# A change to a kernel

A Trainium2 kernel in Tile for eight cores. Each change is traced through the code before it is run; then its result is given, and at the end why.

## The inputs

From the reference program:

~~~python
kernel_name = 'mk_xattn_ffn_d1_seqx_r4_c6ec25'
~~~

The reference program's inputs, by name, type and shape, before any split over the cores:

~~~text
x: bfloat16 [16, 128, 256]
ctx_1024: bfloat16 [16, 128, 256]
L0_xattn_wqg: bfloat16 [256]
L0_xattn_bqg: bfloat16 [256]
L0_xattn_wkg: bfloat16 [256]
L0_xattn_bkg: bfloat16 [256]
L0_xattn_wvg: bfloat16 [256]
L0_xattn_bvg: bfloat16 [256]
L0_xattn_wql: bfloat16 [256]
L0_xattn_bql: bfloat16 [256]
L0_xattn_wkl: bfloat16 [256]
L0_xattn_bkl: bfloat16 [256]
L0_xattn_wvl: bfloat16 [256]
L0_xattn_bvl: bfloat16 [256]
L0_xattn_wp: bfloat16 [256]
L0_xattn_bp: bfloat16 [256]
L0_ffn_gate_w: bfloat16 [256, 8]
L0_ffn_w1: bfloat16 [8, 256, 1024]
L0_ffn_b1: bfloat16 [8, 1024]
L0_ffn_w2: bfloat16 [8, 1024, 256]
L0_ffn_b2: bfloat16 [8, 256]
~~~

## The kernel

This version passes the check below.

~~~python
from contextlib import ExitStack
import concourse.bass as bass
import concourse.tile as tile
from concourse import mybir
from concourse.libnrt import PhysicalAddress, get_dma_mask_from_physical, logical_to_physical_core_id
BF = mybir.dt.bfloat16
F16 = mybir.dt.float16
F32 = mybir.dt.float32
I32 = mybir.dt.int32
ALU = mybir.AluOpType
ACTF = mybir.ActivationFunctionType
AX = mybir.AxisListType
ET = mybir.EngineType
def input_shard_spec():
    ax = ("core_a", "core_b", "hbm")
    return {
        "x": (ax, None, None),
        "ctx_1024": (ax, None, None),
        "L0_ffn_w1": (None, None, "hbm"),
        "L0_ffn_b1": (None, "hbm"),
        "L0_ffn_w2": (None, "hbm", None),
    }
def kernel(tc, ins, outs):
    nc = tc.nc
    P = 128
    NW = (5, 2, 6, 8, 6, 10)
    x, ctx, out = ins["x"], ins["ctx_1024"], outs[0]
    L = lambda n: ins["L0_xattn_" + n]
    row = lambda ap: ap[:].unsqueeze(0)
    V, A, G, T, S = nc.vector, nc.scalar, nc.gpsimd, nc.tensor, nc.sync
    with (
        tc.sbuf_pool(name="const", bufs=1) as cp,
        tc.sbuf_pool(name="wk", bufs=1) as wp,
        tc.sbuf_pool(name="wgt", bufs=1) as wg,
        tc.sbuf_pool(name="hp", bufs=2) as hp,
        tc.psum_pool(name="po_", bufs=2) as pp,
        tc.manual_schedule(engines={ET.PE, ET.Activation, ET.DVE, ET.Pool, ET.SP}),
        ExitStack() as late,
    ):
        early = ExitStack()
        pa = early.enter_context(tc.psum_pool(name="pa", bufs=3))
        ph = early.enter_context(tc.psum_pool(name="ph", bufs=3))
        def bank(shape, dt, name, pool=None):
            pool = pool or pa
            return pool.tile(shape, dt, name=name, tag="bank")
        xs = wp.tile([P, 2, 256], BF, name="xs")
        cs = wp.tile([P, 2, 256], BF, name="cs")
        wq = cp.tile([P, 2, 256], BF, name="wq")
        krow = cp.tile([P, 2, 2, 256], BF, name="krow")
        brow = cp.tile([P, 2, 256], BF, name="brow")
        vv = cp.tile([5, 256], BF, name="vv")
        wpr = cp.tile([1, 256], BF, name="wpr")
        gw = cp.tile([P, 2, 8], BF, name="gw")
        b1r = cp.tile([P, 128], BF, name="b1r")
        b2r = cp.tile([8, 256], BF, name="b2r")
        w1t = [wg.tile([P, 2, 512], BF, name=f"w1_{e}") for e in range(8)]
        w2t = [wg.tile([P, 4, 256], BF, name=f"w2_{e}") for e in range(8)]
        def load_w(i):
            e = i // 2
            if i % 2 == 0:
                S.dma_start(out=w1t[e][:], in_=ins["L0_ffn_w1"][e, :, :].rearrange("(k p) f -> p k f", p=P))
            else:
                S.dma_start(out=w2t[e][:], in_=ins["L0_ffn_w2"][e, :, :].rearrange("(t p) d -> p t d", p=P))
        vrow = lambda i: vv[i:i + 1, :]
        A.preload_act_table_set("natural_log_exp_and_others")
        S.dma_start(out=xs[:], in_=x[:, :, :].rearrange("b n c -> n b c"))
        A.dma_start(out=cs[:], in_=ctx[:, :, :].rearrange("b n c -> n b c"))
        bro = lambda n: row(L(n)).to_broadcast([P, 256])
        S.dma_start(out=krow[:, 0, 0, :], in_=bro("wkg"))
        A.dma_start(out=wq[:, 0, :], in_=bro("wqg"))
        S.dma_start(out=krow[:, 0, 1, :], in_=bro("wkl"))
        A.dma_start(out=wq[:, 1, :], in_=bro("wql"))
        S.dma_start(out=gw[:], in_=ins["L0_ffn_gate_w"][:, :].rearrange("(k p) e -> p k e", p=P))
        S.dma_start(out=wpr[:], in_=row(L("wp")))
        S.dma_start(out=vrow(0), in_=row(L("bp")))
        ident = cp.tile([P, P], BF, name="ident")
        V.memset(ident[:], 0.0)
        V.memset(b1r[:], 0.0)
        G.affine_select(out=ident[:], in_=ident[:], compare_op=ALU.not_equal, fill=1.0, base=0, pattern=[[-1, P]], channel_multiplier=1)
        for i, n in ((0, "bqg"), (1, "bql")):
            G.dma_start(out=brow[:, i, :], in_=bro(n))
        for i, n in ((0, "bkg"), (1, "bkl")):
            G.dma_start(out=krow[:, 1, i, :], in_=bro(n))
        for i, n in ((2, "wvl"), (4, "bvl")):
            G.dma_start(out=vrow(i), in_=row(L(n)))
        load_w(0)
        for i, n in ((1, "wvg"), (3, "bvg")):
            S.dma_start(out=vrow(i), in_=row(L(n)))
        for i in range(1, 3):
            load_w(i)
        S.dma_start(out=b1r[0:32, :], in_=ins["L0_ffn_b1"][:, :].rearrange("e (t f) -> (e t) f", f=128))
        load_w(3)
        load_w(4)
        S.dma_start(out=b2r[:], in_=ins["L0_ffn_b2"][:, :])
        for i in range(5, 10):
            load_w(i)
        tri = cp.tile([P, P], BF, name="tri")
        ones = cp.tile([P, P], BF, name="ones")
        tie = cp.tile([1, 2, 8], BF, name="tie")
        epsc = cp.tile([P, 1], F32, name="epsc")
        aTb = [wp.tile([P, 4, P], BF, name=f"aTb{b}") for b in range(2)]
        V.memset(ones[:], 1.0)
        step1 = cp.tile([P, 18], F32, name="step1")
        mskp = cp.tile([P, 2, 9], BF, name="mskp")
        msk = mskp[:, :, 0:8]
        V.memset(mskp[:], 0.0)
        V.memset(step1[:], 1.0)
        V.memset(step1[:, 8:9], 0.0)
        mcs = cp.tile([P, 19], BF, name="mcs")
        V.memset(mcs[:, 0:1], 0.0)
        V.memset(epsc[:], 1e-5)
        ci = wp.tile([1, 19], I32, name="ci")
        for i, c in enumerate((1, 2, 256)):
            V.memset(ci[0:1, i:i + 1], c)
        least = cp.tile([1, 2, 8], F32, name="least")
        V.memset(least[0:1, 0, :], 1.0)
        V.memset(least[0:1, 1, :], 0.0)
        cx = wp.tile([1, 16], I32, name="cx")
        gz = cp.tile([P, 2, 2, 2, 8], BF, name="gz")
        V.memset(gz[:], 0.0)
        for b in range(2):
            V.memset(aTb[b][:], 0.0)
        ctp = bank([P, 2, 2, 128], BF, "ctp")
        xtp = bank([P, 2, 2, 128], BF, "xtp")
        warm = [bank([P, 4, 128], F32, "warm0")]
        def keep_warm(n, wide=False):
            for _ in range(n):
                if wide:
                    T.matmul(warm[-1][:], lhsT=ones[:], rhs=ones[:].unsqueeze(1).to_broadcast([P, 4, 128]), start=True, stop=True)
                else:
                    T.matmul(warm[-1][:, 0, :], lhsT=ones[:], rhs=ones[:], start=True, stop=True)
        keep_warm(NW[0], True)
        yT = wp.tile([P, 2, 768], BF, name="yT")
        yP = wp.tile([P, 2, 768], BF, name="yP")
        yr = wp.tile([P, 2, 512], BF, name="yr")
        xo = wp.tile([P, 2, 768], BF, name="xo")
        xr = wp.tile([P, 2, 768], BF, name="xr")
        yl = [wp.tile([P, 2, 256], BF, name=f"yl{i}") for i in range(7)]
        y7 = wp.tile([P, 2, 768], BF, name="y7")
        for t in yl[0:4]:
            V.memset(t[:], 0.0)
        for t in yl[4:6]:
            A.copy(out=t[:], in_=aTb[0][:].rearrange("p (k a) n -> p k (a n)", k=2))
        st = wp.tile([P, 2, 6], F32, name="st")
        mv = wp.tile([P, 2, 2], F32, name="mv")
        rs = wp.tile([P, 2], F32, name="rs")
        q0 = wp.tile([P, 2, 256], BF, name="q0")
        qq = wp.tile([P, 2, 2, 256], BF, name="qq")
        kk = [wp.tile([P, 2, 256], BF, name=f"kk{b}") for b in range(2)]
        gmean = cp.tile([P, 8], F32, name="gmean")
        gwc = cp.tile([P, 2, 8], F32, name="gwc")
        wp2 = cp.tile([P, 2], F32, name="wp2")
        xT = wp.tile([P, 2, 2, 128], BF, name="xT")
        cT = wp.tile([P, 2, 2, 128], BF, name="cT")
        colp = bank([P, 12], F32, "colp", ph)
        for b in range(2):
            V.bn_stats(out=st[:, b, :], in_=xs[:, b, :])
            V.bn_aggr(out=mv[:, b, :], in_=st[:, b, :])
            A.activation(out=rs[:, b:b + 1], in_=mv[:, b, 1:2], func=ACTF.Ln, bias=epsc[:], scale=1.0)
            A.activation(out=rs[:, b:b + 1], in_=rs[:, b:b + 1], func=ACTF.Exp, scale=-0.5)
        def mk_kk(eng, b, g):
            eng.tensor_tensor(out=kk[b][:, g, :], in0=cs[:, b, :], in1=krow[:, 0, g, :], op=ALU.mult)
        def mk_q0(b):
            V.tensor_scalar(out=q0[:, b, :], in0=xs[:, b, :], scalar1=mv[:, b, 0:1], scalar2=rs[:, b:b + 1], op0=ALU.subtract, op1=ALU.mult)
        def mk_qq(b, g):
            V.tensor_tensor(out=qq[:, b, g, :], in0=q0[:, b, :], in1=wq[:, g, :], op=ALU.mult)
        mk_kk(G, 1, 0)
        mk_kk(V, 0, 0)
        mk_q0(0)
        mk_kk(V, 0, 1)
        mk_qq(0, 0)
        mk_qq(0, 1)
        mk_q0(1)
        mk_kk(V, 1, 1)
        mk_qq(1, 0)
        for h in range(2):
            for b in range(2):
                T.transpose(ctp[:, h, b, :], cs[:, b, h * 128:(h + 1) * 128], ident[:])
        for h in range(2):
            for b in range(2):
                T.transpose(xtp[:, h, b, :], xs[:, b, h * 128:(h + 1) * 128], ident[:])
        A.copy(out=cT[:], in_=ctp[:])
        A.copy(out=xT[:], in_=xtp[:])
        scs = [bank([P, 4, 64], F32, f"sc{b}", ph) for b in range(2)]
        begun = {}
        def sc_mm(b, bq, bk, gs=(0, 1), stop=False):
            for g in gs:
                for p in range(2):
                    for u in range(2):
                        c = p * 128 + u * 64
                        lt = brow[:, g, c:c + 64] if bq else qq[:, b, g, c:c + 64]
                        rt = krow[:, 1, g, c:c + 64] if bk else kk[b][:, g, c:c + 64]
                        T.matmul(scs[b][u * 64:(u + 1) * 64, g * 2 + p, :], lhsT=lt, rhs=rt, start=(b, u) not in begun, stop=(stop and g == 1 and p == 1), skip_group_check=True)
                        begun[b, u] = True
        mxs = [wp.tile([P, 2, 4], F32, name=f"mx{b}") for b in range(2)]
        def row_max(b):
            V.tensor_reduce(out=mxs[b][:, 0, :], in_=scs[b][:], axis=AX.X, op=ALU.max)
        def neg_max(b):
            V.tensor_scalar(out=mxs[b][:, 1, :], in0=mxs[b][:, 0, :], scalar1=-1.0 / 16.0, scalar2=None, op0=ALU.mult)
        a, c = (0,), (1,)
        keep_warm(NW[1])
        sc_mm(0, True, False)
        sc_mm(0, True, True, a)
        sc_mm(0, False, False, a)
        sc_mm(0, False, True, a)
        sc_mm(0, False, False, c)
        sc_mm(0, True, True, c)
        sc_mm(0, False, True, c, stop=True)
        row_max(0)
        mk_qq(1, 1)
        sc_mm(1, True, True)
        for h in range(2):
            T.matmul(colp[:, 8 + h:9 + h], lhsT=wpr[0:1, h * 128:(h + 1) * 128], rhs=ones[0:1, 0:1], start=True, stop=True)
        for k in range(2):
            T.matmul(colp[:, 0:8], lhsT=ones[:], rhs=gw[:, k, :], start=(k == 0), stop=(k == 1))
        sc_mm(1, True, False)
        for g in range(2):
            sc_mm(1, False, True, (g,))
            sc_mm(1, False, False, (g,), stop=True)
        colb = bank([P, 2, 6], BF, "colb", pp)
        b1c = cp.tile([P, 48], F32, name="b1c")
        for h in range(2):
            T.transpose(colb[:, h, 0:5], vv[:, h * 128:(h + 1) * 128], ident[0:5, 0:5])
        keep_warm(NW[2])
        neg_max(0)
        V.tensor_scalar(out=gmean[:], in0=colp[:, 0:8], scalar1=1.0 / 256.0, scalar2=None, op0=ALU.mult)
        V.tensor_scalar(out=wp2[:], in0=colp[:, 8:10], scalar1=2.0, scalar2=None, op0=ALU.mult)
        V.tensor_tensor(out=gwc[:], in0=gw[:], in1=gmean[:].unsqueeze(1).to_broadcast([P, 2, 8]), op=ALU.subtract)
        tiei = cp.tile([1, 2, 8], F32, name="tiei")
        G.iota(tiei[:], pattern=[[0, 2], [1, 8]], base=0, channel_multiplier=0, allow_small_or_imprecise_dtypes=True)
        G.tensor_scalar(out=tie[:], in0=tiei[:], scalar1=-1e-30, scalar2=None, op0=ALU.mult)
        gh = cp.tile([P, 2, 2, 8], BF, name="gh")
        gwp = cp.tile([P, 2, 8], F32, name="gwp")
        gph = cp.tile([P, 2, 2, 8], BF, name="gph")
        G.tensor_copy(out=gh[:, 0, :, :], in_=gwc[:])
        G.tensor_tensor(out=gh[:, 1, :, :], in0=gwc[:], in1=gh[:, 0, :, :], op=ALU.subtract)
        G.tensor_tensor(out=gwp[:], in0=gwc[:], in1=wp2[:].unsqueeze(2).to_broadcast([P, 2, 8]), op=ALU.mult)
        G.tensor_copy(out=gph[:, 0, :, :], in_=gwp[:])
        G.tensor_tensor(out=gph[:, 1, :, :], in0=gwp[:], in1=gph[:, 0, :, :], op=ALU.subtract)
        for u in range(2):
            G.tensor_copy(out=gz[u * 64:(u + 1) * 64, u, :, :, :], in_=gph[u * 64:(u + 1) * 64, :, :, :])
        w64 = cp.tile([P, 2, 2, 64], BF, name="w64")
        for p in range(2):
            V.tensor_scalar(out=w64[:, :, p, :], in0=ident[:].rearrange("k (u d) -> k u d", u=2), scalar1=wp2[:, p:p + 1], scalar2=None, op0=ALU.mult)
        vT = {(g, h): wp.tile([P, 2, 128], BF, name=f"vT{g}{h}") for g in range(2) for h in range(2)}
        exs = [wp.tile([P, 4, 64], F32, name=f"ex{b}") for b in range(2)]
        sms = [wp.tile([P, 4], F32, name=f"sm{b}") for b in range(2)]
        ats = [wp.tile([P, 4, 64], BF, name=f"at{b}") for b in range(2)]
        rcs = [wp.tile([P, 4], F32, name=f"r{b}") for b in range(2)]
        vcol = cp.tile([P, 2, 6], F32, name="vcol")
        bpc = cp.tile([P, 2], BF, name="bpc")
        def recip(b, js):
            V.reciprocal(out=rcs[b][:, js], in_=sms[b][:, js])
        def norm_a(b, js):
            V.tensor_tensor(out=ats[b][:, js, :], in0=exs[b][:, js, :], in1=rcs[b][:, js].unsqueeze(2).to_broadcast([P, 2, 64]), op=ALU.mult)
        ja, jb = slice(0, 2), slice(2, 4)
        def mk_vT(eng, g, h):
            eng.tensor_scalar(out=vT[g, h][:], in0=cT[:, h, :, :], scalar1=vcol[:, h, 1 + g:2 + g], scalar2=vcol[:, h, 3 + g:4 + g], op0=ALU.mult, op1=ALU.add)
        for j in range(4):
            A.activation(out=exs[0][:, j, :], in_=scs[0][:, j, :], func=ACTF.Exp, scale=1.0 / 16.0, bias=mxs[0][:, 1, j:j + 1], accum_out=sms[0][:, j:j + 1])
        row_max(1)
        V.tensor_copy(out=vcol[:, :, 0:5], in_=colb[:, :, 0:5])
        V.tensor_copy(out=bpc[:], in_=colb[:, :, 0])
        neg_max(1)
        for j in range(4):
            A.activation(out=exs[1][:, j, :], in_=scs[1][:, j, :], func=ACTF.Exp, scale=1.0 / 16.0, bias=mxs[1][:, 1, j:j + 1], accum_out=sms[1][:, j:j + 1])
        recip(0, ja)
        mk_vT(V, 0, 0)
        norm_a(0, ja)
        recip(0, jb)
        mk_vT(V, 1, 1)
        norm_a(0, jb)
        recip(1, ja)
        norm_a(1, ja)
        recip(1, jb)
        norm_a(1, jb)
        mk_vT(G, 0, 1)
        mk_vT(G, 1, 0)
        iotap1 = cp.tile([P, 512], F16, name="iotap1")
        G.affine_select(out=tri[:], in_=ones[:], compare_op=ALU.is_ge, fill=0.0, base=0, pattern=[[1, P]], channel_multiplier=-1)
        G.iota(iotap1[:], pattern=[[1, 512]], base=1, channel_multiplier=0, allow_small_or_imprecise_dtypes=True)
        for t in (xo, xr):
            G.memset(t[:, :, 512:768], 0.0)
        zps = bank([P, 2, 8], F32, "zps", ph)
        def z_pre():
            T.matmul(zps[:], lhsT=ones[0:1, :], rhs=tie[:], start=True, stop=False, skip_group_check=True)
            for b in range(2):
                for p in range(2):
                    for l in range(2):
                        T.matmul(zps[:, b, :], lhsT=xT[:, p, b, :], rhs=gh[:, l, p, :], start=False, stop=False, skip_group_check=True)
            for p in range(2):
                for l in range(2):
                    T.matmul(zps[:], lhsT=bpc[:, p:p + 1].to_broadcast([P, P]), rhs=gh[:, l, p, :].unsqueeze(1).to_broadcast([P, 2, 8]), start=False, stop=False, skip_group_check=True)
        pos = []
        def po_pre(b):
            po = bank([P, 256], F32, f"po{b}", pp)
            T.matmul(po[:], lhsT=ident[:], rhs=xs[:, b, :], start=True, stop=False, skip_group_check=True)
            T.matmul(po[:], lhsT=ones[0:1, :], rhs=vv[0:1, :], start=False, stop=False, skip_group_check=True)
            pos.append(po)
        po_pre(0)
        po_pre(1)
        z_pre()
        keep_warm(NW[3])
        wps, whi = [None] * 2, [None] * 2
        atps = [[None] * 2 for _ in range(2)]
        def w_mm(b):
            wps[b] = bank([P, 4, 2, 8], F32, f"wps{b}")
            for j in range(4):
                for u in range(2):
                    T.matmul(wps[b][u * 64:(u + 1) * 64, j, :, :], lhsT=ats[b][:, j, :], rhs=gz[:, u, :, j % 2, :], start=(j == 0), stop=(j == 3), skip_group_check=True)
        def tr_mm(b):
            atps[b] = [bank([P, 4, 64], F32, f"atp{b}{u}", (pa, ph)[b]) for u in range(2)]
            for j in range(4):
                for u in range(2):
                    sl = slice(u * 64, (u + 1) * 64)
                    T.matmul(atps[b][u][sl, j, :], lhsT=ats[b][:, j, :], rhs=w64[:, u, j % 2, :], start=True, stop=True)
        def a_ev(b):
            if b == 0:
                A.copy(out=aTb[b][0:64, :, 0:64], in_=atps[b][0][0:64, :, :])
            else:
                V.tensor_copy(out=aTb[b][0:64, :, 0:64], in_=atps[b][0][0:64, :, :])
            A.copy(out=aTb[b][64:128, :, 64:128], in_=atps[b][1][64:128, :, :])
        def w_ev(b):
            whi[b] = wp.tile([P, 4, 8], BF, name=f"whi{b}")
            with nc.allow_low_precision(reason="sum of two fp32, rounded once"):
                V.tensor_reduce(out=whi[b][:], in_=wps[b][:].rearrange("p j l e -> p j e l"), axis=AX.X, op=ALU.add)
        def z_mm(b):
            for j in range(4):
                g, p = j // 2, j % 2
                T.matmul(zps[:, b, :], lhsT=vT[g, p][:, b, :], rhs=whi[b][:, j, :], start=False, stop=(j == 3), skip_group_check=True)
        def po_mm(b):
            for p in range(2):
                for g in range(2):
                    T.matmul(pos[b][:, p * 128:(p + 1) * 128], lhsT=vT[g, p][:, b, :], rhs=aTb[b][:, g * 2 + p, :], start=False, stop=(p == 1 and g == 1), skip_group_check=True)
        m8 = wp.tile([P, 2, 8], F32, name="m8")
        st2 = wp.tile([P, 2, 6], F32, name="st2")
        mv2 = wp.tile([P, 2, 2], F32, name="mv2")
        rs2 = wp.tile([P, 2], F32, name="rs2")
        nmr = wp.tile([P, 2], F32, name="nmr")
        xn = wp.tile([P, 2, 256], BF, name="xn")
        tr_mm(0)
        w_mm(0)
        a_ev(0)
        w_ev(0)
        tr_mm(1)
        w_mm(1)
        po_mm(0)
        a_ev(1)
        w_ev(1)
        po_mm(1)
        z_mm(0)
        z_mm(1)
        cum = bank([P, 48], F32, "cum")
        gp = bank([P, 4, 8], F32, "gp")
        warm.append(bank([P, 4, 128], F32, "warm1"))
        groups = ((1,), (2,), (3,), (4,), (5,), (6,), (7,))
        slot = {r: (g, i) for g, rs_ in enumerate(groups) for i, r in enumerate(rs_)}
        mine = wp.tile([P, 2, 256], BF, name="mine")
        every = [wp.tile([P, len(rs_), 512], BF, name=f"every{g}") for g, rs_ in enumerate(groups)]
        with tc.collective(replica_groups=[list(range(8))], shared_outs=[xr[:], cx[:], yr[:]] + [t[:] for t in every], sems=4 + len(groups)) as cc:
            xsems, ysem, csem = cc.sems[0:2], cc.sems[2], cc.sems[3]
            def to_peer(sem, moves):
                for arm in tc.SwitchCoreId([ET.Pool], n=128):
                    me, peer = (logical_to_physical_core_id(arm.logical ^ i, arm.node_id_4, trn_type="TRN2") for i in (0, 1))
                    pa_ = PhysicalAddress.from_phys(peer, node_id=arm.node_id_4)
                    mask = get_dma_mask_from_physical(me, peer)
                    assert bin(mask).count("1") == 16
                    for dst, src in moves:
                        cc.remote_dma(dst, src, remote_sem=sem, pid=pa_.pnc, routing_id=pa_.rid, dma_engine_mask=mask)
            V.bn_stats(out=st2[:, 0, :], in_=pos[0][:])
            V.bn_aggr(out=mv2[:, 0, :], in_=st2[:, 0, :])
            T.matmul(cum[:, 0:32], lhsT=b1r[0:32, :], rhs=ident[0:32, 0:32], start=True, stop=False, skip_group_check=True)
            for k in range(2):
                T.matmul(cum[:, 32 + 8 * k:40 + 8 * k], lhsT=b2r[:, k * 128:(k + 1) * 128], rhs=ident[0:8, 0:8], start=False, stop=(k == 1), skip_group_check=True)
            def rstd(b):
                A.activation(out=rs2[:, b:b + 1], in_=mv2[:, b, 1:2], func=ACTF.Ln, bias=epsc[:], scale=1.0)
                A.activation(out=rs2[:, b:b + 1], in_=rs2[:, b:b + 1], func=ACTF.Exp, scale=-0.5)
            rstd(0)
            for b in range(2):
                V.max(out=m8[:, b, :], in_=zps[:, b, :])
            for b in range(2):
                V.tensor_scalar(out=mskp[:, b, 0:8], in0=zps[:, b, :], scalar1=m8[:, b, 1:2], scalar2=None, op0=ALU.is_ge)
            V.tensor_tensor_scan(out=mcs[:, 1:19], data0=step1[:], data1=mskp[:].rearrange("p b e -> p (b e)"), initial=0.0, op0=ALU.mult, op1=ALU.add)
            def norm_x(b):
                V.scalar_tensor_tensor(out=nmr[:, b:b + 1], in0=mv2[:, b, 0:1], scalar=-1.0, in1=rs2[:, b:b + 1], op0=ALU.mult, op1=ALU.mult)
                A.activation(out=xn[:, b, :], in_=pos[b][:], func=ACTF.Identity, scale=rs2[:, b:b + 1], bias=nmr[:, b:b + 1])
            norm_x(0)
            A.copy(out=b1c[:], in_=cum[:])
            V.bn_stats(out=st2[:, 1, :], in_=pos[1][:])
            keep_warm(NW[4])
            for b in range(2):
                T.matmul(gp[:, 1 + b, :], lhsT=tri[:], rhs=mskp[:, b, 0:8], start=(b == 0), stop=False, skip_group_check=True)
            T.matmul(gp[:, 2, :], lhsT=ones[:], rhs=mskp[:, 0, 0:8], start=False, stop=False, skip_group_check=True)
            for b in range(2):
                T.matmul(gp[:, 1:4, :], lhsT=ones[:], rhs=mcs[:, 9 * b:9 * b + 8].unsqueeze(1).to_broadcast([P, 3, 8]), start=False, stop=False, skip_group_check=True)
            for b in range(2):
                T.matmul(gp[:, 0, :], lhsT=ones[:], rhs=mskp[:, b, 0:8], start=False, stop=(b == 1), skip_group_check=True)
            keep_warm(NW[5])
            pm = wp.tile([P, 2, 8], F32, name="pm")
            V.tensor_tensor(out=pm[:], in0=gp[:, 1:3, :], in1=msk, op=ALU.mult)
            V.bn_aggr(out=mv2[:, 1, :], in_=st2[:, 1, :])
            rstd(1)
            G.memset(yl[6][:], 0.0)
            g8 = wp.tile([P, 2, 8], F32, name="g8")
            for b in range(2):
                V.max(out=g8[:, b, :], in_=pm[:, b, :])
            V.scalar_tensor_tensor(out=ci[0:1, 3:19].rearrange("p (a e) -> p a e", a=2), in0=gp[0:1, 0:4:3, :], scalar=512.0, in1=least[:], op0=ALU.min, op1=ALU.max)
            to_peer(csem, [(cx[:], ci[0:1, 3:19])])
            gate = wp.tile([1, 2, 8], I32, name="gate")
            S.dma_start(out=gate[:, 0, :], in_=ci[0:1, 11:19])
            load_w(10)
            load_w(11)
            pc = [[wp.tile([P, 512], BF, name=f"p{c}_{b}") for b in range(2)] for c in range(2)]
            for b in range(2):
                for c in range(2):
                    V.tensor_scalar(out=pc[c][b][:], in0=iotap1[:], scalar1=g8[:, b, c:c + 1], scalar2=None, op0=ALU.is_equal)
                    if (b, c) == (0, 0):
                        norm_x(1)
            A.preload_act_table(ACTF.Gelu)
            og = wp.tile([P, 2, 8], F32, name="og")
            s1 = wp.tile([P, 2], F32, name="s1")
            sg = wp.tile([P, 2], F32, name="sg")
            pb = wp.tile([P, 512], BF, name="pb")
            V.tensor_tensor(out=pb[:], in0=pc[0][1][:], in1=pc[1][1][:], op=ALU.add)
            for b in range(2):
                V.scalar_tensor_tensor(out=og[:, b, :], in0=zps[:, b, :], scalar=m8[:, b, 0:1], in1=pm[:, b, :], op0=ALU.is_ge, op1=ALU.mult)
            V.tensor_reduce(out=s1[:], in_=og[:], axis=AX.X, op=ALU.max)
            V.tensor_tensor(out=sg[:], in0=s1[:], in1=g8[:, :, 0], op=ALU.is_equal)
            cst, regs = {}, {0: {}, 1: {}}
            base = {0: 0, 1: 8}
            why = "counts of 256 tokens, each expert at most once per token"
            engs = (("pe", T, ET.PE), ("act", A, ET.Activation), ("dve", V, ET.DVE))
            def load_counts(own, key, eng, et):
                if key == "dve":
                    src = ci[0:1, 0:19] if own == 0 else cx[0:1, 0:16]
                    _, v = nc.values_load_multi_w_load_instructions(src, engines=[et], min_val=0, max_val=512, skip_runtime_bounds_check_because="clamped to 512")
                    offs[own, key], v = v[-8:], [nc.s_assert_within(i, 1, 256, skip_runtime_bounds_check_because=why) for i in v[:-8]]
                else:
                    src = ci[0:1, 0:11] if own == 0 else cx[0:1, 0:8]
                    _, v = nc.values_load_multi_w_load_instructions(src, engines=[et], min_val=1, max_val=256, skip_runtime_bounds_check_because=why)
                if own == 0:
                    cst[key], v = v[0:3], v[3:]
                r1, r2, r256 = cst[key]
                un = (r1, r1)
                shp = [[(r1, n), un if key == "pe" else (r256, r2), un, un] for n in v]
                sets = [(key, base[own], shp)]
                if key == "pe":
                    sets.append(("pe0", base[own] + 16, [[(0, n), un, un, un] for n in v]))
                if key == "act" or (key, own) == ("dve", 0):
                    sets.append((key + "1", base[own] + 16, [[(r1, n), un, un, un] for n in v]))
                for k, b0, sh in sets:
                    rg = regs[own][k] = [eng.shape_register(b0 + i) for i in range(8)]
                    for i in (0, 1):
                        eng.move_shape(rg[4 * i:4 * i + 4], sh[4 * i:4 * i + 4])
            offs = {}
            def load_offs(own, key, et):
                src = ci[0:1, 11:19] if own == 0 else cx[0:1, 8:16]
                _, v = nc.values_load_multi_w_load_instructions(src, engines=[et], min_val=0, max_val=512, skip_runtime_bounds_check_because="clamped to 512")
                offs[own, key] = v
            for i in (1, 2):
                load_counts(0, *engs[i])
            cc.wait_inc(csem, 16, acquire=[cx[:]])
            load_counts(1, *engs[1])
            dz = wp.tile([P, 2], F32, name="dz")
            G.tensor_tensor(out=dz[:], in0=m8[:, :, 0], in1=m8[:, :, 1], op=ALU.subtract)
            G.tensor_tensor(out=dz[:], in0=dz[:], in1=rs2[:], op=ALU.mult)
            G.memset(y7[:, :, 256:512], 0.0)
            G.tensor_scalar(out=sg[:], in0=sg[:], scalar1=2.0, scalar2=1.0, op0=ALU.mult, op1=ALU.subtract)
            th = wp.tile([P, 2], F32, name="th")
            wsl = wp.tile([P, 2, 2], F32, name="wsl")
            ths = wp.tile([P, 2], F32, name="ths")
            dg = [[wp.tile([P, P], BF, name=f"dg{c}{b}") for b in range(2)] for c in range(2)]
            hTs, pws, ys, xls = {}, {}, {}, {}
            NO = 2
            seq = [(0, e) for e in range(NO)] + [(1, e) for e in range(8)] + [(0, e) for e in range(NO, 8)]
            PL = NO + 7
            def prep(v):
                o, e = seq[v]
                if e == 0:
                    xls[v] = (xo, xr)[o]
                    return
                xls[v] = hp.tile([P, 2, 256], BF, name="xl", bufs=6)
                V.tensor_copy(out=xls[v][:], in_=(xo, xr)[o][:, :, bass.ds(offs[o, "dve"][e], 256)])
            def fc1(v):
                o, e = seq[v]
                hTs[v] = hp.tile([P, 4, 256], BF, name="hT", bufs=4)
                rp, ra = regs[o]["pe"][e], regs[o]["act"][e]
                for f2 in range(2):
                    hb = bank([P, 2, 256], F32, "hb", eps[f2])
                    for i in range(2):
                        f = 2 * f2 + i
                        c = e * 4 + f
                        if f2 == 0:
                            T.matmul(hb[:, i, :].shape_from_register(rp), lhsT=b1r[:], rhs=ident[:, c:c + 1].to_broadcast([P, 256]).shape_from_register(regs[o]["pe0"][e]),
                                     start=(i == 0), stop=False, skip_group_check=True)
                        for k in range(2):
                            T.matmul(hb[:, i, :].shape_from_register(rp), lhsT=w1t[e][:, k, f * 128:(f + 1) * 128],
                                     rhs=xls[v][:, k, 0:256].shape_from_register(rp), start=(f2 == 1 and i == 0 and k == 0), stop=(k == 1), skip_group_check=True)
                    if f2 == 0:
                        A.activation(out=hTs[v][:, 0:2, :].shape_from_register(ra), in_=hb[:].shape_from_register(ra), func=ACTF.Gelu)
                    else:
                        r1 = regs[o]["act1"][e]
                        for i in range(2):
                            A.activation(out=hTs[v][:, 2 + i, :].shape_from_register(r1), in_=hb[:, i, :].shape_from_register(r1), func=ACTF.Gelu, bias=b1c[:, e * 4 + 2 + i:e * 4 + 3 + i])
            def fc2(v):
                o, e = seq[v]
                rp, rd = regs[o]["pe"][e], regs[o]["dve"][e]
                yb = bank([P, 2, 256], F32, "yb", eps[v % 2])
                for f in range(4):
                    for k in range(2):
                        T.matmul(yb[:, k, :].shape_from_register(rp), lhsT=w2t[e][:, f, k * 128:(k + 1) * 128],
                                 rhs=hTs[v][:, f, :].shape_from_register(rp), start=(f == 0 and k == 0), stop=(f == 3), skip_group_check=True)
                y = yl[6 if v == 14 else v % 6]
                if o == 0:
                    rd = regs[0]["dve1"][e]
                    for k in range(2):
                        V.tensor_scalar(out=y[:, k, :].shape_from_register(rd), in0=yb[:, k, :].shape_from_register(rd), scalar1=b1c[:, 32 + 8 * k + e:33 + 8 * k + e], scalar2=None, op0=ALU.add)
                else:
                    V.tensor_copy(out=y[:].shape_from_register(rd), in_=yb[:].shape_from_register(rd))
            def put(v):
                o, e = seq[v]
                eng, key = (V, "dve") if v > PL - 3 else (G, "pool")
                eng.tensor_copy(out=(y7 if v == 15 else (yT, yP)[o])[:, :, bass.ds(offs[o, key][e], 256)], in_=yl[6 if v == 14 else v % 6][:])
            def ptp(q):
                pt = bank([P, 256], F32, "ptp", eps[(q + 1) % 2])
                for b in range(2):
                    for c in range(2):
                        T.matmul(pt[:, b * 128:(b + 1) * 128], lhsT=pc[c][b][:, q * 128:(q + 1) * 128], rhs=dg[c][b][:], start=(b == 0 and c == 0), stop=(c == 1), skip_group_check=True)
                pws[q] = wp.tile([P, 256], BF, name=f"pw{q}")
                A.copy(out=pws[q][:], in_=pt[:])
            yps = {}
            def y_ev(q):
                ys[q] = wp.tile([P, 256], BF, name=f"y{q}")
                if q == 2:
                    V.tensor_copy(out=ys[q][:], in_=yps[q][:])
                else:
                    A.copy(out=ys[q][:], in_=yps[q][:])
            def trans_r(q):
                yps[q] = y01[:, q, :] if q < 2 else bank([P, 256], F32, "yp", eps[q % 2])
                for k in range(2):
                    T.matmul(yps[q][:, k * 128:(k + 1) * 128], lhsT=yr[:, k, q * 128:(q + 1) * 128], rhs=ident[:], start=(q != 1 and k == 0), stop=False, skip_group_check=True)
            def trans(q, y=yT):
                for k in range(2):
                    T.matmul(yps[q][:, k * 128:(k + 1) * 128], lhsT=y[:, k, q * 128:(q + 1) * 128], rhs=ident[:], start=False, stop=(k == 1 and (q == 1 or y is y7)), skip_group_check=True)
            def comb_mm(q, bs=(0, 1)):
                for b in bs:
                    T.matmul(pos[b][:], lhsT=pws[q][:, b * 128:(b + 1) * 128], rhs=ys[q][:], start=False, stop=(q == 3), skip_group_check=True)
            load_offs(0, "pool", ET.Pool)
            gx = [[bank([P, 256], F32, f"gx{i}{k}", (ph, pa)[i]) for k in range(2)] for i in range(2)]
            for n, (b, p) in enumerate(((0, pc[0][0]), (0, pc[1][0]), (1, pb))):
                if n == 2:
                    load_counts(0, *engs[0])
                for i in range(2):
                    for k in range(2):
                        T.matmul(gx[i][k][:], lhsT=xn[:, b, k * 128:(k + 1) * 128], rhs=p[:, i * 256:(i + 1) * 256], start=(n == 0), stop=(n == 2))
            load_counts(1, *engs[0])
            for i in range(2):
                V.tensor_copy(out=xo[:, 0, i * 256:(i + 1) * 256], in_=gx[i][0][:])
                A.copy(out=xo[:, 1, i * 256:(i + 1) * 256], in_=gx[i][1][:])
            A.activation(out=th[:], in_=dz[:], func=ACTF.Tanh, scale=0.5)
            early.close()
            eps = [late.enter_context(tc.psum_pool(name=f"ep{i}", bufs=3)) for i in range(2)]
            S.dma_start(out=gate[:, 1, :], in_=xo[0:1, 1, 496:512].bitcast(I32))
            for i in range(12, 16):
                load_w(i)
            prep(0)
            fc1(0)
            for i in range(2):
                to_peer(xsems[i], [(xr[:, k, i * 256:(i + 1) * 256], xo[:, k, i * 256:(i + 1) * 256]) for k in range(2)])
            for i in range(2):
                cc.wait_inc(xsems[i], 32, acquire=[xr[:, :, i * 256:(i + 1) * 256]])
            load_offs(1, "pool", ET.Pool)
            G.memset(yT[:, :, 256:512], 0.0)
            G.tensor_tensor(out=ths[:], in0=th[:], in1=sg[:], op=ALU.mult)
            for c in range(2):
                G.tensor_scalar(out=wsl[:, :, c], in0=ths[:], scalar1=0.5 - c, scalar2=0.5, op0=ALU.mult, op1=ALU.add)
            load_counts(1, *engs[2])
            prep(1)
            for v in (2, 3, 4):
                prep(v)
            ahead = {PL - 1: PL + 1, PL: PL + 1}
            nxt = 1
            for v in range(16):
                while nxt <= min(15, ahead.get(v, v + 2)):
                    fc1(nxt)
                    nxt += 1
                if v == 15:
                    y01 = bank([P, 2, 256], F32, "y01", eps[0])
                    for q in range(2):
                        trans_r(q)
                if v == 15:
                    put(14)
                fc2(v)
                if v < 12:
                    put(v)
                if v + 5 < 16:
                    prep(v + 5)
                if v < 2:
                    for b in range(2):
                        V.tensor_scalar(out=dg[v][b][:], in0=ident[:], scalar1=wsl[:, b, v:v + 1], scalar2=None, op0=ALU.mult)
                if 12 < v < 15:
                    put(v - 1)
                if v == 15:
                    put(15)
                    for q in (2, 3):
                        trans_r(q)
                    for q in range(4):
                        trans(q)
                    for q in range(2):
                        y_ev(q)
                if 3 < v < 8:
                    ptp(v - 4)
                if v == PL:
                    to_peer(ysem, [(yr[:, k, :], yP[:, k, 0:512]) for k in range(2)])
                    cc.wait_inc(ysem, 32, acquire=[yr[:]])
            for q in (2, 3):
                trans(q, y7)
            for q in (2, 3):
                y_ev(q)
            for q in range(2):
                comb_mm(q)
            for b in range(2):
                for q in (2, 3):
                    comb_mm(q, (b,))
            V.tensor_copy(out=mine[:, 0, :], in_=pos[0][:])
            A.copy(out=mine[:, 1, :], in_=pos[1][:])
            for arm in tc.SwitchCoreId([ET.Pool, ET.SP, ET.Activation], n=128):
                r = arm.logical % 8
                phys = [logical_to_physical_core_id(arm.logical - r + i, arm.node_id_4, trn_type="TRN2") for i in range(8)]
                if r == 0:
                    far = {0: 0, 4: 1, 6: 2, 2: 4}
                    order = sorted(range(1, 8), key=lambda i: (far[(phys[i] ^ phys[0]) & 6] + 2 * (phys[i] & 1) * (phys[i] // 2 != phys[0] // 2), i))
                    gs = [(slot[i][0], (i,)) for i in order]
                    for g, rs_ in gs:
                        cc.wait_inc(cc.sems[4 + g], sum(bin(get_dma_mask_from_physical(phys[i], phys[0])).count("1") for i in rs_), acquire=[every[g][:]])
                    S.dma_start(out=out[0:2, :, :].rearrange("b n c -> n b c"), in_=mine[:])
                    for n, (g, rs_) in enumerate(gs):
                        (A, S)[n % 2].dma_start(out=out[2 * rs_[0]:2 * rs_[-1] + 2, :, :].rearrange("q n c -> n q c"),
                                                in_=every[g][:].rearrange("p r (b c) -> p (r b) c", b=2))
                else:
                    pa_ = PhysicalAddress.from_phys(phys[0], node_id=arm.node_id_4)
                    g, i = slot[r]
                    cc.remote_dma(every[g][:, i, :], mine[:].rearrange("p b c -> p (b c)"), remote_sem=cc.sems[4 + g], pid=pa_.pnc, routing_id=pa_.rid,
                                  dma_engine_mask=get_dma_mask_from_physical(phys[r], phys[0]))
~~~

## The check

Each version is built for the chip and then run in the instruction-level simulator with its race detector on. The run must end, and the outputs must be finite and agree with the reference within bounds. A version can fail by a data race, a semaphore race, a deadlock, NaN or inf, wrong values, a read of memory that it has not written, or a refusal by the build. The simulator fills memory that was never written with NaN and refuses most reads of bytes that still belong to an earlier tile. Tile gives a tile its slot at its first write; tiles of one tag take their slots in the order in which the code first writes them, while other ready work may be reordered; a deadlock over slots is found when the kernel is built.

## Change 1, to the kernel above

~~~diff
--- before.py
+++ after.py
@@ -52,7 +52,7 @@
         wpr = cp.tile([1, 256], BF, name="wpr")
         gw = cp.tile([P, 2, 8], BF, name="gw")
         b1r = cp.tile([P, 128], BF, name="b1r")
-        b2r = cp.tile([8, 256], BF, name="b2r")
+        b2r = cp.tile([P, 256], BF, name="b2r")
         w1t = [wg.tile([P, 2, 512], BF, name=f"w1_{e}") for e in range(8)]
         w2t = [wg.tile([P, 4, 256], BF, name=f"w2_{e}") for e in range(8)]
         def load_w(i):
@@ -76,6 +76,7 @@
         ident = cp.tile([P, P], BF, name="ident")
         V.memset(ident[:], 0.0)
         V.memset(b1r[:], 0.0)
+        V.memset(b2r[:], 0.0)
         G.affine_select(out=ident[:], in_=ident[:], compare_op=ALU.not_equal, fill=1.0, base=0, pattern=[[-1, P]], channel_multiplier=1)
         for i, n in ((0, "bqg"), (1, "bql")):
             G.dma_start(out=brow[:, i, :], in_=bro(n))
@@ -91,7 +92,7 @@
         S.dma_start(out=b1r[0:32, :], in_=ins["L0_ffn_b1"][:, :].rearrange("e (t f) -> (e t) f", f=128))
         load_w(3)
         load_w(4)
-        S.dma_start(out=b2r[:], in_=ins["L0_ffn_b2"][:, :])
+        S.dma_start(out=b2r[0:8, :], in_=ins["L0_ffn_b2"][:, :])
         for i in range(5, 10):
             load_w(i)
         tri = cp.tile([P, P], BF, name="tri")
@@ -218,7 +219,7 @@
             sc_mm(1, False, True, (g,))
             sc_mm(1, False, False, (g,), stop=True)
         colb = bank([P, 2, 6], BF, "colb", pp)
-        b1c = cp.tile([P, 48], F32, name="b1c")
+        b1c = cp.tile([P, 32], F32, name="b1c")
         for h in range(2):
             T.transpose(colb[:, h, 0:5], vv[:, h * 128:(h + 1) * 128], ident[0:5, 0:5])
         keep_warm(NW[2])
@@ -350,7 +351,7 @@
         po_mm(1)
         z_mm(0)
         z_mm(1)
-        cum = bank([P, 48], F32, "cum")
+        cum = bank([P, 32], F32, "cum")
         gp = bank([P, 4, 8], F32, "gp")
         warm.append(bank([P, 4, 128], F32, "warm1"))
         groups = ((1,), (2,), (3,), (4,), (5,), (6,), (7,))
@@ -369,9 +370,7 @@
                         cc.remote_dma(dst, src, remote_sem=sem, pid=pa_.pnc, routing_id=pa_.rid, dma_engine_mask=mask)
             V.bn_stats(out=st2[:, 0, :], in_=pos[0][:])
             V.bn_aggr(out=mv2[:, 0, :], in_=st2[:, 0, :])
-            T.matmul(cum[:, 0:32], lhsT=b1r[0:32, :], rhs=ident[0:32, 0:32], start=True, stop=False, skip_group_check=True)
-            for k in range(2):
-                T.matmul(cum[:, 32 + 8 * k:40 + 8 * k], lhsT=b2r[:, k * 128:(k + 1) * 128], rhs=ident[0:8, 0:8], start=False, stop=(k == 1), skip_group_check=True)
+            T.matmul(cum[:], lhsT=b1r[0:32, :], rhs=ident[0:32, 0:32], start=True, stop=True)
             def rstd(b):
                 A.activation(out=rs2[:, b:b + 1], in_=mv2[:, b, 1:2], func=ACTF.Ln, bias=epsc[:], scale=1.0)
                 A.activation(out=rs2[:, b:b + 1], in_=rs2[:, b:b + 1], func=ACTF.Exp, scale=-0.5)
@@ -422,10 +421,6 @@
             sg = wp.tile([P, 2], F32, name="sg")
             pb = wp.tile([P, 512], BF, name="pb")
             V.tensor_tensor(out=pb[:], in0=pc[0][1][:], in1=pc[1][1][:], op=ALU.add)
-            for b in range(2):
-                V.scalar_tensor_tensor(out=og[:, b, :], in0=zps[:, b, :], scalar=m8[:, b, 0:1], in1=pm[:, b, :], op0=ALU.is_ge, op1=ALU.mult)
-            V.tensor_reduce(out=s1[:], in_=og[:], axis=AX.X, op=ALU.max)
-            V.tensor_tensor(out=sg[:], in0=s1[:], in1=g8[:, :, 0], op=ALU.is_equal)
             cst, regs = {}, {0: {}, 1: {}}
             base = {0: 0, 1: 8}
             why = "counts of 256 tokens, each expert at most once per token"
@@ -446,7 +441,7 @@
                 sets = [(key, base[own], shp)]
                 if key == "pe":
                     sets.append(("pe0", base[own] + 16, [[(0, n), un, un, un] for n in v]))
-                if key == "act" or (key, own) == ("dve", 0):
+                if key == "act":
                     sets.append((key + "1", base[own] + 16, [[(r1, n), un, un, un] for n in v]))
                 for k, b0, sh in sets:
                     rg = regs[own][k] = [eng.shape_register(b0 + i) for i in range(8)]
@@ -459,13 +454,14 @@
                 offs[own, key] = v
             for i in (1, 2):
                 load_counts(0, *engs[i])
+            for b in range(2):
+                V.scalar_tensor_tensor(out=og[:, b, :], in0=zps[:, b, :], scalar=m8[:, b, 0:1], in1=pm[:, b, :], op0=ALU.is_ge, op1=ALU.mult)
             cc.wait_inc(csem, 16, acquire=[cx[:]])
             load_counts(1, *engs[1])
             dz = wp.tile([P, 2], F32, name="dz")
             G.tensor_tensor(out=dz[:], in0=m8[:, :, 0], in1=m8[:, :, 1], op=ALU.subtract)
             G.tensor_tensor(out=dz[:], in0=dz[:], in1=rs2[:], op=ALU.mult)
             G.memset(y7[:, :, 256:512], 0.0)
-            G.tensor_scalar(out=sg[:], in0=sg[:], scalar1=2.0, scalar2=1.0, op0=ALU.mult, op1=ALU.subtract)
             th = wp.tile([P, 2], F32, name="th")
             wsl = wp.tile([P, 2, 2], F32, name="wsl")
             ths = wp.tile([P, 2], F32, name="ths")
@@ -506,17 +502,15 @@
                 o, e = seq[v]
                 rp, rd = regs[o]["pe"][e], regs[o]["dve"][e]
                 yb = bank([P, 2, 256], F32, "yb", eps[v % 2])
+                if o == 0:
+                    for k in range(2):
+                        T.matmul(yb[:, k, :].shape_from_register(rp), lhsT=b2r[:, k * 128:(k + 1) * 128], rhs=ident[:, e:e + 1].to_broadcast([P, 256]).shape_from_register(regs[o]["pe0"][e]),
+                                 start=(k == 0), stop=False, skip_group_check=True)
                 for f in range(4):
                     for k in range(2):
                         T.matmul(yb[:, k, :].shape_from_register(rp), lhsT=w2t[e][:, f, k * 128:(k + 1) * 128],
-                                 rhs=hTs[v][:, f, :].shape_from_register(rp), start=(f == 0 and k == 0), stop=(f == 3), skip_group_check=True)
-                y = yl[6 if v == 14 else v % 6]
-                if o == 0:
-                    rd = regs[0]["dve1"][e]
-                    for k in range(2):
-                        V.tensor_scalar(out=y[:, k, :].shape_from_register(rd), in0=yb[:, k, :].shape_from_register(rd), scalar1=b1c[:, 32 + 8 * k + e:33 + 8 * k + e], scalar2=None, op0=ALU.add)
-                else:
-                    V.tensor_copy(out=y[:].shape_from_register(rd), in_=yb[:].shape_from_register(rd))
+                                 rhs=hTs[v][:, f, :].shape_from_register(rp), start=(o == 1 and f == 0 and k == 0), stop=(f == 3), skip_group_check=True)
+                V.tensor_copy(out=yl[6 if v == 14 else v % 6][:].shape_from_register(rd), in_=yb[:].shape_from_register(rd))
             def put(v):
                 o, e = seq[v]
                 eng, key = (V, "dve") if v > PL - 3 else (G, "pool")
@@ -570,12 +564,15 @@
             for i in range(2):
                 cc.wait_inc(xsems[i], 32, acquire=[xr[:, :, i * 256:(i + 1) * 256]])
             load_offs(1, "pool", ET.Pool)
+            load_counts(1, *engs[2])
+            prep(1)
+            V.tensor_reduce(out=s1[:], in_=og[:], axis=AX.X, op=ALU.max)
+            V.tensor_tensor(out=sg[:], in0=s1[:], in1=g8[:, :, 0], op=ALU.is_equal)
             G.memset(yT[:, :, 256:512], 0.0)
+            G.tensor_scalar(out=sg[:], in0=sg[:], scalar1=2.0, scalar2=1.0, op0=ALU.mult, op1=ALU.subtract)
             G.tensor_tensor(out=ths[:], in0=th[:], in1=sg[:], op=ALU.mult)
             for c in range(2):
                 G.tensor_scalar(out=wsl[:, :, c], in0=ths[:], scalar1=0.5 - c, scalar2=0.5, op0=ALU.mult, op1=ALU.add)
-            load_counts(1, *engs[2])
-            prep(1)
             for v in (2, 3, 4):
                 prep(v)
             ahead = {PL - 1: PL + 1, PL: PL + 1}
~~~

### Trace

1. The hunks, in order.
 - `b2r` becomes `[P, 256]`.
 - A `V.memset(b2r[:], 0.0)` is added.
 - The DMA of `L0_ffn_b2` targets `b2r[0:8, :]`.
 - `b1c` and `cum` shrink from 48 to 32 columns, and `cum` gets one matmul with start and stop.
 - The `og`, `s1`, `sg` group leaves its place after `pb`.
 - The `dve1` shape-register set goes away.
 - The two `og` operations land after the own-count loads.
 - The Pool `sg` scaling leaves its old place.
 - `fc2` adds two bias matmuls into `yb` for `o == 0` and one `V.tensor_copy` for both owners.
 - `s1`, `sg` and the Pool scaling reappear after `prep(1)`, with `load_counts(1, *engs[2])` and `prep(1)` moved ahead of the yT memset.

2. Does the wider `b2r` hold only written bytes? The memset covers all 128 rows of 256 bf16, then the DMA fills rows 0 to 7. The two overlap, so the DMA on SP has to follow the memset on DVE; Tile tracks the write-after-write on the tile. The memset is DVE's third instruction and waits for nothing on SP, so the SP queue cannot be held for ever. Each partition still takes 512 bytes, because a tile of 8 rows already reserves its bytes on all partitions. There is no growth.

3. The narrower `b1c`: is a column past 31 read? The remaining read is `b1c[:, e * 4 + 2 + i:e * 4 + 3 + i]`. For e = 0, i = 0 that is column 2; for e = 3, i = 1 column 15; for e = 7, i = 1 column 31. The read at `32 + 8 * k + e` went with the removed `tensor_scalar`. `cum[:]` is `[128, 32]`; `lhsT=b1r[0:32, :]` has K = 32, M = 128, and `ident[0:32, 0:32]` gives 32 columns. `A.copy(out=b1c[:], in_=cum[:])` matches at 32 by 32. The removed matmuls carried the last stop, which the new one carries itself.

4. Does the bias matmul select the right row? `lhsT=b2r[:, k * 128:(k + 1) * 128]` is K = 128, M = 128. The moving operand is column e of `ident`, one at partition e and zero elsewhere, repeated n times by `pe0`, whose shape is `(0, n)`. The product at row m is `b2r[e, k*128+m]` in every column. For e = 0 that is b2 row 0, for e = 7 row 7. Rows 8 to 127 contribute zero times zero, which is finite because of the memset. `regs[o]["pe0"]` is filled for both owners by `if key == "pe"`, and PE's own counts are loaded between the gx rounds, before any `fc2`.

5. Accumulation in `yb`, with the written-bits followed. Its shape `[P, 2, 256]` in fp32 is 2048 bytes, exactly one bank. For v = 0, owner 0, e = 0: bias k = 0 has start true, which clears the bits of the bank and writes columns 0..n-1. Bias k = 1 has start false, finds clear bits at 256..256+n-1 and overwrites. Then f = 0 has `start=(o == 1 and ...)` false, so both halves add. f = 3 stops. By the Trainium skill's PSUM page a matmul without the first flag adds where the bit is set and overwrites where it is clear, so the order is sound. For v = 2, owner 1, no bias is issued; f = 0, k = 0 starts and k = 1 overwrites on clear bits. For v = 15, owner 0, e = 7, the sequence is that of v = 0. One matmul group at a time is in this bank, on one queue.

6. Does owner 1 lose its bias, or owner 0 gain it twice? Owner 1 had a plain copy before as well, and still has. Owner 0 had the bias in the removed `tensor_scalar`; it now comes from PE alone. The sum is unchanged up to fp32 order, and the bias is the same bf16 data.

7. Is `regs[0]["dve"]` present, and does it cover the right columns? `load_counts(0, *engs[2])` makes `sets = [(key, base[own], shp)]` before the `act` test, so registers 0..7 are filled. Its shape is `(r1, n), (r256, r2)`: two halves 256 apart, n columns each. `yb` and the `yl` tile are both `[P, 2, 256]`, so the halves line up. n is at least 1 by `least[0:1, 0, :]` = 1, and the columns read are exactly those step 5 wrote. Owner 1 uses registers 8..15, so the two sets do not overlap. `act1` stays at 16..23 and 24..31. The remaining `regs[...]["dve1"]` user is gone. Columns of `yl` past n hold older finite data or the earlier zero fill, and `put` reads all 256; those fills are untouched by the diff.

8. The delayed `og`: does `zps` survive until then? `zps` sits in `ph`, tag "bank", three slots. After it come `atp10`, `atp11`, then `gx00`, `gx01`. A gx tile may inherit the bank of `zps`; its first matmul then waits for the `og` reads. Could that wait close a cycle? DVE reaches `og` after `pc`, `pb` and `load_counts(0, dve)`, whose source `ci` was written earlier on DVE. None of these need a gx tile. The gx evacuation `V.tensor_copy(out=xo...` stands later on DVE. So `og` completes first and PE proceeds. The reads also precede `early.close()`, so no late pool can hold those bytes. `pm` and `m8` are not rewritten in between.

9. The late `s1` and `sg`: is each written before its reader? DVE order is now xo copies, `prep(0)`, `load_counts(1, dve)`, `prep(1)`, `s1`, `sg`. Pool's scaling of `sg` comes after in the code and reads what DVE wrote; `ths` follows it, then `wsl`, then `dg` on DVE after `fc2(0)`. The same-engine step `s1` to `sg`, and the Pool steps, are dependencies Tile gives semaphores to. `g8` has no later writer. `s1` and `sg` are SBUF tiles of `wp`, still open.

10. Can Pool and DVE now block each other, across cores included? Pool waits on DVE's `sg`. DVE waits before it on `cx`, which the peer's Pool sends right after writing `ci`, long before. Pool's `to_peer(xsems...)` needs `xo`, from DVE and ACT copies ahead of all this. So each core has sent both messages before it waits on `sg`, and the peer's waits are met. After `sg`, DVE's `fc2(0)` copy needs PE and ACT on own data only, and `dg` needs `wsl`, which Pool can finish. `put(0)` on Pool follows the DVE copy of v = 0; `wsl` precedes it on Pool. No cycle appears. The semaphore increments and counts of `csem`, `xsems` and `ysem` are untouched.

11. Is `prep(1)` earlier on DVE harmful? It reads `xo` at offset plus 256; columns 512..767 are zeroed by Pool long before, and `offs[0, "dve"]` was set in `load_counts(0, dve)`. Its tile `xl` is the first of six slots.

12. Weighing. No fault has been met. The riskiest new access is the delayed DVE read of `zps` against the reuse of its bank by the gx tiles; it is closed by the `og` lines standing before the gx matmuls and needing no gx tile. The second is the accumulation start in `yb`, closed by `start=(k == 0)` on the bias together with `o == 1` on the weights. The forecast is that the check is passed, with a small remainder for what the builder does with the moved waits.

Verdict before the run: it passes the check (chance of passing: 92 in 100).

### Result

The version passed the check.

## Why change 1 passed

A near version read memory that it had not written, or went out of bounds:

~~~text
concourse.bass_interp.WorkerFailure: Worker process crashed during simulation: 3 (exit code 1), 4 (exit code 1), 5 (exit code 1), 6 (exit code 1), 8 (exit code 1)
Worker 3 raised RuntimeError: Attempt to read data for sbuf tensor sg_726 (id: 119) accessed memory that's uninitialized
(The other workers' errors are in this exception's `raised`, and on stderr.)
~~~

From that version to this one:

~~~diff
--- before.py
+++ after.py
@@ -565,4 +565,8 @@
                 cc.wait_inc(xsems[i], 32, acquire=[xr[:, :, i * 256:(i + 1) * 256]])
             load_offs(1, "pool", ET.Pool)
+            load_counts(1, *engs[2])
+            prep(1)
+            V.tensor_reduce(out=s1[:], in_=og[:], axis=AX.X, op=ALU.max)
+            V.tensor_tensor(out=sg[:], in0=s1[:], in1=g8[:, :, 0], op=ALU.is_equal)
             G.memset(yT[:, :, 256:512], 0.0)
             G.tensor_scalar(out=sg[:], in0=sg[:], scalar1=2.0, scalar2=1.0, op0=ALU.mult, op1=ALU.subtract)
@@ -570,8 +574,4 @@
             for c in range(2):
                 G.tensor_scalar(out=wsl[:, :, c], in0=ths[:], scalar1=0.5 - c, scalar2=0.5, op0=ALU.mult, op1=ALU.add)
-            load_counts(1, *engs[2])
-            prep(1)
-            V.tensor_reduce(out=s1[:], in_=og[:], axis=AX.X, op=ALU.max)
-            V.tensor_tensor(out=sg[:], in0=s1[:], in1=g8[:, :, 0], op=ALU.is_equal)
             for v in (2, 3, 4):
                 prep(v)
~~~

The easiest place to break was the moved `sg` group. `sg` has two writers on different engines. DVE writes it in `V.tensor_tensor(out=sg[:], in0=s1[:], in1=g8[:, :, 0], op=ALU.is_equal)`, and then Pool rescales it in place in `G.tensor_scalar(out=sg[:], in0=sg[:], scalar1=2.0, ...)`.

Here the `s1` and `sg` lines on DVE come before the Pool line, so Pool's read depends on DVE's write.

The near version has the same instructions with the Pool scaling and `ths` traced before the DVE lines. Its message reads "sbuf tensor sg_726 (id: 119) accessed memory that's uninitialized". The message names the tensor, not the instruction, but `sg` has only two readers, the Pool scaling and `ths`. In the near version both stand before the DVE write, and the scaling is the first of them, with no earlier writer to wait for. The deciding rule comes from the code together with Tile's tracking of accesses in the order in which they are written: a write placed later gives an earlier read nothing to wait for.

The other risks are closed too. `og` still reads `zps` ahead of the gx matmuls that may reuse its bank, and ahead of `early.close()`. In `fc2` the bias carries `start=(k == 0)` for owner 0, and the weights carry `start=(o == 1 and f == 0 and k == 0)`, so the written-bits of the bank of `yb` are cleared once per call. `V.memset(b2r[:], 0.0)` writes rows 8 to 127 before the K = 128 bias matmul reads them.

On a chip. No chip run of this version is shown, and a pass in the simulator leaves that open.

The trace in hindsight. Step 9 decided it: "Pool's scaling of `sg` comes after in the code and reads what DVE wrote". The near version's message confirms that this was the exposed point.

Step 10 is false in "DVE's `fc2(0)` copy needs PE and ACT on own data only". At v = 0 the loop runs `fc1(1)` and `fc1(2)` first, and `seq[2]` is (1, 0), which reads the peer's `xr`; PE also runs `load_counts(1, *engs[0])` on `cx` before that. DVE itself runs `prep(3)` and `prep(4)`, which read `xr`, between `sg` and that copy. There is still no cycle, since Pool sends both messages before its `sg` scaling. Step 10 is also wrong if its "right after writing `ci`" is read of Pool: DVE writes `ci`, and Pool only sends it.

The pass settles the doubts over deadlock and over the builder's handling of the moved lines, in the simulator. No step rested on left-out lines.

To carry over. When a group of instructions on one engine is moved later, check that every reader of its results on another engine, in-place updates included, still stands after the write in the code; Tile gives a read no wait for a write traced after it.
